# A change to a kernel

A Trainium2 kernel in Tile. Each change is traced through the code before it is run; then its result is given, and at the end why.

## The inputs

From the reference program:

~~~python
kernel_name = 'mk_prb_d2_jaxref_r4_862a79'
~~~

The reference program's inputs, by name, type and shape:

~~~text
L0_attn_x: float32 [2, 2048, 256]
L0_attn_Wqa: float32 [256, 64]
L0_attn_Wqb: float32 [64, 256]
L0_attn_Wkva: float32 [256, 32]
L0_attn_Wkvb: float32 [32, 128]
L0_attn_Wout: float32 [256, 256]
L0_attn_bout: float32 [256]
L0_ffn_Wg: float32 [256, 8]
L0_ffn_W_in: float32 [8, 256, 1024]
L0_ffn_W_out: float32 [8, 512, 256]
L1_attn_key_param: float32 [1, 32, 256]
L1_attn_Wq: float32 [256, 256]
L1_attn_bq: float32 [256]
L1_attn_Wk: float32 [256, 256]
L1_attn_bk: float32 [256]
L1_attn_Wv: float32 [256, 256]
L1_attn_bv: float32 [256]
L1_attn_Wo: float32 [256, 256]
L1_attn_bo: float32 [256]
L1_ffn_gate_w: float32 [8, 256]
L1_ffn_lb_bias: float32 [8]
L1_ffn_expert_gate_w: float32 [8, 128, 256]
L1_ffn_expert_up_w: float32 [8, 128, 256]
L1_ffn_expert_down_w: float32 [8, 256, 128]
L1_ffn_shared_gate_w: float32 [256, 256]
L1_ffn_shared_up_w: float32 [256, 256]
L1_ffn_shared_down_w: float32 [256, 256]
~~~

## The kernel

This version passes the check below. Parts that the changes do not touch are left out, as marked.

~~~python
from contextlib import ExitStack
from itertools import cycle
import numpy as np
import concourse.bass as bass
import concourse.bass_types as bass_types
import concourse.tile as tile
from concourse import mybir
from concourse.masks import make_identity
from concourse._compat import with_exitstack
F32 = mybir.dt.float32
I32 = mybir.dt.int32
F32R = mybir.dt.float32r
# ... lines 13 to 16 left out
PSUM = bass.MemoryType.PSUM
DRAM = bass.MemoryType.DRAM
B, S, E = 2, 2048, 256
NT = B * S
P = 128
NTILE = NT // P
NE = 8
CAP = 1280
CAP0 = 1152
NSLOT = NE * CAP
# ... lines 27 to 29 left out
ROW = E + 2
# ... lines 31 to 33 left out
C_TRI, C_UP, C_REV, C_BASE, C_INVK, C_BLK, C_BLK4, C_KB, C_END = 0, 128, 256, 264, 272, 304, 336, 340, 341
# ... lines 35 to 45 left out
    def __init__(self):
        self.tasks, self.rings = [], []
    def ring(self, n):
        self.rings.append([n, []])
        return self.rings[-1]
    def hold(self, ring):
        h = Plan.Hold()
        h.ring, h.users = ring, []
        return h
    def add(self, eng, ns, f, after=(), new=(), use=(), lag=0, rank=0, sub=0):
        t = Plan.Task()
        t.eng, t.ns, t.f, t.after, t.new, t.lag, t.rank, t.sub = eng, ns, f, list(after), list(new), lag, rank, sub
# ... lines 58 to 73 left out
        ready = [t for t in self.tasks if t.left == 0]
# ... lines 75 to 106 left out
        assert all(t.end is not None for t in self.tasks)
class Pinned:
    def __init__(self, tc, eng):
        self.tc, self.eng = tc, eng
# ... lines 111 to 113 left out
def bc(ap, axis, shape):
    return ap.unsqueeze(axis).broadcast_to(shape)
# ... lines 116 to 123 left out
):
    nc = tc.nc
    V, A, G, PE, SP = nc.vector, nc.scalar, nc.gpsimd, nc.tensor, nc.sync
    keep = ctx.enter_context(tc.tile_pool(name="keep", bufs=1))
    dram = ctx.enter_context(tc.tile_pool(name="dram", bufs=1, space=DRAM))
    buf = dram.tile([NSLOT, ROW], F32, name="buf")
    oe = dram.tile([2 * NT, E], F32, name="oe")
    x1 = dram.tile([NT + P, E], F32, name="x1")
# ... lines 132 to 140 left out
    tri = cst_sb[:, C_TRI:C_TRI + P]
# ... lines 142 to 144 left out
    invk = cst_sb[:, C_INVK:C_INVK + NPAT]
    ident = keep.tile([P, P], F32, name="ident")
# ... lines 147 to 156 stand in the diff
    meta = keep.tile([P, 2, NTILE, 2], F32, name="meta")
    gate_sb = meta[:, :, :, 1]
    most = keep.tile([P, 1], F32, name="most")
    longer = keep.tile([P, 1], I32, name="longer")
    def layernorm_steps(pool, xs, mean, rstd, tiles, pin=lambda ins: ins, newton=None):
# ... lines 162 to 203 left out
    def top2_steps(p, p2, key, kmx, oh, val, n, pin=lambda ins: ins):
# ... lines 205 to 220 left out
    csp = cctx.enter_context(tc.tile_pool(name="csp", bufs=1, side="right"))
    cs_sb = csp.tile([P, 2, S], F32, name="cs_sb")
    low = csp.tile([P, NT], F32, name="low")
    cs_flat = cs_sb.rearrange("p i s -> p (i s)")
    NW_E = 2 * 2 * FF + 4 * E
    w0 = [(v[:, 0:4 * FF].rearrange("p (c f) -> p c f", c=2), v[:, 4 * FF:NW_E].rearrange("p (c e) -> p c e", c=4))
          for v in (cs_flat, low)]
# ... lines 228 to 262 stand in the diff
            pin(PE.matmul(*args, **kw))
        def flip(*args):
            pin(PE.transpose(*args))
        def sdma(*args):
            pin(SP.dma_start(*args))
# ... lines 268 to 271 left out
        G.iota(number, pattern=[[0, 2], [P, NTILE]], base=0, channel_multiplier=1)
        G.tensor_copy(meta[:, :, :, 0], number)
        V.tensor_copy(sel16, bc(ident[0:16, 0:16], 1, [16, 8, 16]))
        for g in range(4):
            r0 = 64 - 64 * (g % 2) + 2 * (g // 2)
# ... lines 277 to 279 left out
        def clean_k(i):
            for g in range(4):
                pin(A.activation(ksl[i][:, g].rearrange("p (a n) -> p a n", n=P), bc(ones, 1, [P, 4, P]), AF.Copy,
                                 scale=onecol[:, g:g + 1]))
        st = [{} for _ in range(8)]
        cs16 = {}
        def load_tables(blk):
            cs16[blk] = xgp.tile([P, 2, 512], F32, tag="xt", name="cs16")
# ... lines 288 to 294 stand in the diff
        def fetch(grp):
            st[grp]["x"] = xgp.tile([P, 4, E], F32, tag="xg", name="xg")
# ... lines 297 to 299 left out
        def keep_rows(grp):
            sdma(xnd[512 * grp:512 * grp + 512].rearrange("(c p) d -> p c d", p=P), st[grp]["x"])
        def start_sum(grp):
            sdma(x1[512 * grp:512 * grp + 512], x[512 * grp:512 * grp + 512])
# ... lines 304 to 328 stand in the diff
            ropes["n"] += 1
            pin(V.tensor_tensor(tt[:n], ps[:n], cs_sb[:n, :, pcol:pcol + 512], ALU.mult))
            return tt[:n]
# ... lines 332 to 337 left out
        def rope_low(tt, hi):
            n = tt.shape[0]
            at = 2048 + 512 * (ropes["n"] % 2)
            lo = scr[:n, at:at + 512].bitcast(F32R)
            pin(G.tensor_tensor(lo, tt[:, 0], hi.bitcast(F32), ALU.subtract))
            return lo
        kss, qs, vas = {}, {}, {}
# ... lines 345 to 347 left out
            return rope_products(64, wkv16[64:96, 0:4], wkv16[64:96, 4:8], k_src(b, blk), 512 * blk)
        def make_v(b, blk, eng):
# ... lines 350 to 356 stand in the diff
            cast(eng, va[:, 4 * blk:4 * blk + 4, :, 0:16], pv)
        def write_k(b, blk, part, r):
            sdma(kd[4 * b + blk][:, r::2], bc(part.bitcast(F32), 1, [64, 2, 512]))
# ... lines 360 to 364 left out
        def q_products(jp):
            b, qb, t = jp // 8, jp // 2 % 4, jp % 2 * 2
# ... lines 367 to 375 left out
        parts, mts, mrs = {}, {}, {}
        def half(g):
            return slice(64 * (g % 2), 64 * (g % 2) + 64)
        def maxima(j, i, kb):
            qb = j // 4 % 4
            if (i, kb) == (0, 0):
                parts[j] = atp.tile([P, 4, 4, 4], F32, tag="part", bufs=3, name="part")
            ks, q = kss[j // 16, kb], qs[j]
# ... lines 384 to 390 stand in the diff
                    mm(sc[:, h, :n], lhsT=q[half(g), g, P * i:P * i + P], rhs=ks[half(g), g, :n],
# ... lines 392 to 399 stand in the diff
            nm = atp.tile([P, 4, 4], F32, tag="nm", name="nm")
            pin(V.tensor_reduce(nm, parts[j][:, :, :, 0:qb + 1], AX.X, ALU.max, negate=True))
            mh = atp.tile([P, 4, 4], F32R, tag="mh", name="mh")
            pin(V.tensor_copy(mh, nm))
            by_rows = lambda v: v.rearrange("p i (b a) -> p i a b", a=2)
            mts[j] = atp.tile([P, 4, 8], F32, tag="mt", name="mt")
            rows = mts[j].rearrange("p i (a b s) -> p i a b s", a=2, b=2)
# ... lines 407 to 433 stand in the diff
            last = 4 * (j // 4 % 4) + 3
            lo = max(0, c - last + 3) * P
            n = 512 - lo
            if c == 0:
                avs[j] = psav.tile([P, 512], F32, tag="av", name="av")
# ... lines 439 to 442 left out
        def normalize(j, stage):
# ... lines 444 to 453 left out
            if stage == 2:
                if t == 1:
# ... lines 456 to 462 stand in the diff
                    mm(po[:, i], lhsT=atts[bq][:, u, c0:c0 + P], rhs=wout_sb[:, u], start=u == 0, stop=u == 1)
            if i0 == 0:
                xos[bq] = xgp.tile([P, 4, E], F32, tag="xg", name="xo")
            pin(V.tensor_tensor(xos[bq][:, i0:i0 + 2], po, bc(bout_sb, 1, [P, 2, E]), ALU.add))
        def add_sum(bq):
            pin(G.dma_start(x1[0:NT].rearrange("(t p) d -> p t d", p=P)[:, 4 * bq:4 * bq + 4], xos[bq], accum_op=ALU.add))
        rt = {}
        NK = 2 * NTILE
        def route_choose():
            shp = [P, NTILE, NE]
            for n in "ab":
                rt[n] = xgp.tile([P, 2, NK * NE], F32, tag="xg", name="r" + n)
            ex, key = (rt["b"][:, 0, NTILE * NE * i:NTILE * NE * i + NTILE * NE].rearrange("p (t e) -> p t e", e=NE)
# ... lines 476 to 484 left out
            def shares():
                pin(V.tensor_reduce(mx, ex, AX.X, ALU.add))
                pin(V.reciprocal(rs, mx))
                pin(V.tensor_tensor(lgs, ex, bc(rs, 2, shp), ALU.mult))
# ... lines 489 to 495 stand in the diff
            pin(V.tensor_copy(ek, ps[:, 1].rearrange("p (k e) -> p e k", e=NE)))
            pin(V.tensor_copy(rt["b"][:, 1], ps[:, 0]))
        def route_place():
            ohf = rt["a"][:, 0].rearrange("p (k e) -> p k e", e=NE)
            tot, cum, before = rt["a"][:, 1], rt["b"][:, 0], rt["b"][:, 1]
# ... lines 501 to 523 left out
            def gates():
                pin(V.tensor_tensor(gate_sb, rt["val"], kp.rearrange("p (k t) -> p k t", k=2), ALU.mult))
                pin(V.tensor_tensor(mx, gate_sb[:, 0], gate_sb[:, 1], ALU.add))
                pin(V.tensor_scalar(mx, mx, 1e-9, None, ALU.max))
                pin(V.reciprocal(rs, mx))
# ... lines 529 to 536 stand in the diff
                    sdma(wout_sb[32 * g + 16 * i:32 * g + 16 * i + 16], wout[32 * g:32 * g + 16, i:4:2])
            sdma(bout_sb, bout.broadcast_to([P, E]))
# ... lines 539 to 558 left out
        exs = {}
# ... lines 560 to 563 left out
                    exs["ps"] = psex.tile([P, 2, 256], F32, tag="ex", name="ext")
# ... lines 565 to 568 left out
            pin((A.copy if eng == "A" else V.tensor_copy)(inTx[i % 2][:, :, 0:n], exs["ps"][:, :, 0:n]))
# ... lines 570 to 574 left out
                    exs["ps"] = psex.tile([P, 2, 256], F32, tag="ex", name="exh")
# ... lines 576 to 581 left out
            pin((A.copy if eng == "A" else V.tensor_copy)(ag[i % 2][:, :, f, 0:n], exs["ps"][:, :, 0:n]))
# ... lines 583 to 588 left out
        def ex_down(i):
            e, c0, m = steps_in[i]
            def mul(c, f):
                if (c, f) == (0, 0):
                    exs["ps"] = psex.tile([P, 2, E], F32, tag="ex", name="exy")
                mm(exs["ps"][:, c], lhsT=ag[i % 2][:, 0, f, P * c:P * c + P], rhs=w0[e % 2][1][:, f], start=f == 0, stop=f == 3)
            return [(4 * 256 / 2.4 + 2, lambda c=c, f=f: mul(c, f)) for c in range(m) for f in range(4)]
        def ex_scaled(i, c, eng):
            gate = xsr[:, i % 3, c, E + 1:E + 2]
            if eng == "A":
                pin(A.activation(ysx[:, c], exs["ps"][:, c], AF.Copy, scale=gate))
            else:
                pin(V.tensor_scalar(ysx[:, c], exs["ps"][:, c], gate, None, ALU.mult))
        def ex_places(i):
            m = steps_in[i][2]
            exs["to"] = atp.tile([P, 2], I32, tag="tox", name="tox")
            pin(G.tensor_copy(exs["to"][:, 0:m], xsr[:, i % 3, 0:m, E]))
        def ex_send(i, c):
            pin(G.indirect_dma_start(x1[:], bass.IndirectOffsetOnAxis(ap=exs["to"][:, c:c + 1], axis=0), ysx[:, c], None,
                                     compute_op=ALU.add))
        blk = lambda b, qb: [16 * b + 4 * qb + t for t in range(4)]
        pairs = lambda u, v: [j for uv in zip(u, v) for j in uv]
        order = ([0, 1, 4, 2, 5, 3, 6, 7] + blk(0, 2) + pairs(blk(0, 3), blk(1, 0))
# ... lines 612 to 619 stand in the diff
        def on(eng, dur, ready=0):
            T[eng] = max(T[eng], ready) + dur
            return T[eng] + HOP
        def pe(mode, dur, ready=0):
            mode = FULL.get(mode, mode)
            dur += SWITCH * (mode != model["mode"])
            model["mode"] = mode
            return on("PE", dur, ready)
        def sooner(ready, a, v):
            return "A" if max(T["A"], ready) + a <= max(T["V"], ready) + v else "V"
        def later(eng, dur, ready, f, then=None, rank=1):
            jobs.append([rank, len(jobs) + model["n"], eng, dur, ready, f, then])
            model["n"] += 1
        def flush():
            now, done = T["PE"], False
            for job in sorted(jobs, key=lambda z: z[:2]):
# ... lines 636 to 638 left out
                if eng == "AV":
# ... lines 640 to 642 left out
                    dur, g = dur[eng == "V"], f
# ... lines 644 to 651 left out
                if then:
                    then(end + (LAND if eng == "S" else 0))
                done = True
# ... lines 655 to 661 stand in the diff
            return len(r) - 1
        def give(r, i, t):
            r[i] = t
# ... lines 665 to 672 stand in the diff
        def width(j, c):
            return 512 - P * max(0, c - nch(j) + 4)
        w_main = lambda j, c: 0.3 + 0.7 * width(j, c) / 512
# ... lines 676 to 678 left out
        for j in order:
            main_at[j], unit_at[j] = p, u
# ... lines 681 to 687 stand in the diff
            both_done = at.setdefault(("xd", grp), [])
            both_done.append(t)
# ... lines 690 to 692 left out
        def start_fetch(grp):
# ... lines 694 to 708 left out
                go(0, t)
            later("S", 2 * ISSUE, 0, lambda: fetch(grp), landed, 2)
# ... lines 711 to 738 stand in the diff
            t = use2(1720, "r%d" % n, 0, lambda: box.update(tt=products()))
            free2.append(on("V", 1220, t))
            at["tt"] = INF
            def summed(t):
                def high(t):
                    def low_(t):
                        at["tt"] = t
                        done(box, 1, t)
# ... lines 747 to 753 stand in the diff
                at.setdefault(("w",) + key, []).append(t)
                if len(at[("w",) + key]) == 2:
# ... lines 756 to 758 left out
        def p_keys(b, kb):
# ... lines 760 to 765 left out
            rope(64, lambda: k_products(b, kb), lambda box, r, t: later(
                "S", ISSUE, t, lambda: write_k(b, kb, box["lo" if r else "hi"], r), landed))
# ... lines 768 to 778 stand in the diff
                for j in (2 * jp, 2 * jp + 1):
                    waiting[j] = t
# ... lines 781 to 785 left out
        def q_loads():
            while at["q_next"] < len(order):
                s = at["q_next"]
                j = order[s]
                if j not in waiting or (s >= NQS and when("done", order[s - NQS]) == INF):
                    return
                t = max(waiting[j], 0 if s < NQS else when("done", order[s - NQS]))
                at["q_next"] += 1
                later("S", 2 * ISSUE, t, lambda j=j, s=s: load_q(j, qsl[s % NQS]), lambda t, j=j: at.update({("q", j): t}))
        def p_route():
# ... lines 796 to 798 left out
            def count():
                def run():
                    t = use2(1720, "o", 0, route_count)
                    free2.append(on("V", 2000, t))
                    more = route_place()
                    def go2(k, t):
                        if k == len(more):
                            give(xg, ia, t)
                            give(xg, ib, t)
# ... lines 808 to 814 stand in the diff
                    at["choose"] = t
# ... lines 816 to 823 left out
        for s, j in enumerate(order):
            b, qb = j // 16, j // 4 % 4
# ... lines 826 to 837 left out
        for grp in range(2, 8):
            add_group(grp, GRP0 + GRPN * (grp - 2))
            want(("g", grp), GRP0 + GRPN * (grp - 2) + 1, lambda grp=grp: when("low", grp), 300, lambda grp=grp: p_logits(grp))
        for grp in range(2):
# ... lines 842 to 864 left out
        for due, _, ready, dur, f in natural:
# ... lines 866 to 872 left out
        adds = []
        def p_project(bq, i0):
            if i0 == 0:
                at["xoi", bq] = take(xg)
            t = use2(1720, "p", 0, lambda: project(bq, i0))
# ... lines 878 to 884 stand in the diff
                _, dur, f, then = adds.pop(0)
# ... lines 886 to 890 left out
        def scatter():
            if "routed" not in at or at["routed"] > T["PE"] or scat["ti"] == NTILE:
                return
            now = T["PE"]
# ... lines 895 to 917 left out
        pieces = [("t", 0, 0)] + [("h", 0, f) for f in range(4)]
# ... lines 919 to 921 left out
        ex = {"pos": 0, "left": []}
# ... lines 923 to 937 left out
        def do_ex():
# ... lines 939 to 963 left out
            else:
                ends = []
                def scaled(t):
                    ends.append(t)
                    if len(ends) == m:
                        at["exf"] = max(ends)
                        later("G", 200, max(ends), lambda: ex_places(i), placed, 1)
                def placed(t):
                    load_ahead(i + 3)
                    for c in range(m):
                        adds.append((t, 1550, lambda c=c: ex_send(i, c), lambda t: at.update({"ys": t})))
                for c in range(m):
                    evacuate(370, max(t, at.get("ys", 0)), lambda eng, c=c: ex_scaled(i, c, eng), scaled)
                at["ys"] = INF
# ... lines 978 to 1000 stand in the diff
                    q_loads()
        def k_free(b, kb):
# ... lines 1003 to 1008 left out
        def keys_back():
            for n in range(NKS, 8):
                b, kb = n // 4, n % 4
# ... lines 1012 to 1014 left out
        def do_values():
# ... lines 1016 to 1018 left out
            ready = max(when("es", j, c, 0), when("es", j, c, 1), at.get("av", 0) if c == 0 else 0, when("v", j // 16, c // 4))
# ... lines 1020 to 1023 left out
            if c == nch(j) - 1:
# ... lines 1025 to 1028 left out
                def scaled(t):
                    if j % 2:
                        later("V", 710, t, lambda: normalize(j, 2), lambda t: j % 4 == 3 and projects.append(
                            [j // 4, 0, t]), 0)
# ... lines 1033 to 1046 stand in the diff
            pos["u"] += 1
            if pos["u"] == len(units) or units[pos["u"]][0] != j:
                negate_max(j)
                at["neg", j] = on("V", 750)
                flips.append(j)
# ... lines 1052 to 1096 stand in the diff
                        projects.pop(0)
                    else:
                        projects[0][1] = 2
                    p_project(bq, i0)
                yield t - now + late, t, go
        for i in range(3):
# ... lines 1103 to 1124 stand in the diff
        idle = ones.bitcast(BF16)
        def product():
# ... lines 1127 to 1129 left out
        idle_for, idles = 0, 0
        while pos["av"] < len(avq) or jobs or projects or adds or scat["ti"] < NTILE or ex["pos"] < len(pieces) or not at.get("r0"):
# ... lines 1132 to 1142 left out
            else:
                t1 = min(events) if events else T["PE"] + 500
                if pos["av"] == 0:
# ... lines 1146 to 1152 stand in the diff
            if not prep and not at.get("w0") and at.get("tt", INF) <= T["PE"]:
                at["w0"] = 1
# ... lines 1155 to 1189 left out
        at = spare["at"]
# ... lines 1191 to 1206 left out
    with tc.tile_pool(name="moe", bufs=2) as mp, tc.tile_pool(name="moeh", bufs=3) as hp, \
            tc.tile_pool(name="moetp", bufs=2, space=PSUM) as mtp, \
            tc.tile_pool(name="moepy", bufs=2, space=PSUM) as mpy, \
            tc.tile_pool(name="moeps", bufs=2, space=PSUM) as mps:
# ... lines 1211 to 1217 left out
            to = mp.tile([P, m], I32, tag="to", bufs=4, name="to")
# ... lines 1219 to 1226 left out
                    tp = mtp.tile([P, 512], F32, tag="tp", name="tp")
# ... lines 1228 to 1245 left out
                py = mpy.tile([P, E], F32, tag="py", name="py")
# ... lines 1247 to 1249 left out
                ys = hp.tile([P, E], F32, tag="ys", bufs=6, name="ys")
# ... lines 1251 to 1254 left out
        last = bass_types.dram_disjoint_views(x1[:], 3)
# ... lines 1256 to 1272 left out
                more = mp.tile([P, 1, ROW], F32, tag="more", name="more")
# ... lines 1274 to 1281 left out
    l1x = ctx.enter_context(tc.tile_pool(name="l1x", bufs=1))
# ... lines 1283 to 1286 left out
    scale = l1x.tile([P, NTILE, NE], F32, name="scale")
    with tc.tile_pool(name="l1a", bufs=2) as lp, \
            tc.tile_pool(name="l1c", bufs=1) as lc, \
            tc.tile_pool(name="l1ps", bufs=1, space=PSUM) as lps:
        R = 4 * H1
        NK = 2 * NTILE
# ... lines 1293 to 1295 left out
        TOP = NPAT // 2
# ... lines 1297 to 1318 left out
            ps = lps.tile([P, 512], F32, tag="po", name="small")[:, 0:NPAT]
# ... lines 1320 to 1328 left out
            ps = lps.tile([P, 512], F32, tag="tp", bufs=2, name="big")
# ... lines 1330 to 1334 left out
        ps = lps.tile([P, H1, NPAT], F32, tag="tp", bufs=2, name="big")
# ... lines 1336 to 1341 left out
        ps = lps.tile([P, H1, 16], F32, tag="tp", bufs=2, name="big")
        for ic in range(2):
            PE.matmul(ps, lhsT=keysR[:, ic], rhs=sq["wv"][:, ic], start=ic == 0, stop=False)
        PE.matmul(ps, lhsT=ones[0:1], rhs=bv_sb, start=False, stop=True)
# ... lines 1346 to 1382 left out
                def take(st=st):
                    pV.tensor_tensor(xs, xs, st["at"], ALU.add)
# ... lines 1385 to 1450 left out
                pV.tensor_tensor(scale[:, 4 * grp:4 * grp + 4], st["lg"][:, 0:4 * NE].rearrange("p (i e) -> p i e", e=NE),
                                 bc(lb_sb, 1, [P, 4, NE]), ALU.add)
# ... lines 1453 to 1466 left out
        def activate(after, hold, st, first, ps="ps", tag="h", new=(), use=()):
# ... lines 1468 to 1541 left out
                pV.tensor_copy(tot, st["ps"][:, 1].rearrange("p (k e) -> p e k", e=NE))
# ... lines 1543 to 1554 left out
                pV.tensor_tensor(ke(tot), st["ps"][:, 0].rearrange("p (k e) -> p k e", e=NE),
                                 cum.rearrange("p e k -> p k e"), ALU.add)
# ... lines 1557 to 1645 left out
                        st["xg"] = lp.tile([P, 2, 512], F32, tag="xg", bufs=1, name="xg")
# ... lines 1647 to 1650 left out
                        st["to"] = lp.tile([P, 4], I32, tag="to", bufs=4, name="to")
# ... lines 1652 to 1819 left out
                pV.tensor_tensor(x_sb[:, 16 * b + h], x_sb[:, 16 * b + h], st["po"], ALU.add)
# ... lines 1821 to 1846 left out
        order = [(b, c) for b in range(2) for c in range(4)]
        for n, (b, c) in enumerate(order):
            sparsemax(b, c, flipped[order[n - NZ]] if n >= NZ else [placed["gates"]] if n == NZ - 1 else [])
# ... lines 1850 to 1867 left out
        for grp in range(NG):
# ... lines 1869 to 1880 left out
                to = lp.tile([P, 4], I32, tag="to", bufs=4, name="to")
                A.copy(to, rows[:, :, E])
                xg = lp.tile([P, 2, 512], F32, tag="xg", bufs=1, name="xg")
# ... lines 1884 to 1981 left out
    cst = np.zeros((P, C_END), f)
# ... lines 1983 to 1999 left out
    cos, sin, cst = _constants(np)
# ... lines 2001 to 2027 left out
def kernel(**inputs):
# ... lines 2029 to 2033 left out
    for name, a in _layout(_np, {k: _np.asarray(v) for k, v in inputs.items()}).items():
        a = _np.ascontiguousarray(a)
        arrays[f"in_{name}_dram"] = a
        args[name] = nc.dram_tensor(f"in_{name}_dram", a.shape, mybir.dt.from_np(a.dtype), kind="ExternalInput").ap()
# ... lines 2038 to 2042 left out
~~~

## The check

Each version is built for the chip and then run in the instruction-level simulator with its race detector on. The run must end, and the outputs must be finite and agree with the reference within bounds. A version can fail by a data race, a semaphore race, a deadlock, NaN or inf, wrong values, a read of memory that it has not written, or a refusal by the build. The simulator fills memory that was never written with NaN and refuses most reads of bytes that still belong to an earlier tile. Tile gives a tile its slot at its first write; tiles of one tag take their slots in the order in which the code first writes them, while other ready work may be reordered; a deadlock over slots is found when the kernel is built.

## Change 1, to the kernel above

~~~diff
--- before.py
+++ after.py
@@ -147,10 +147,6 @@
     make_identity(nc, ident)
     ones = keep.tile([P, P], F32, name="ones")
     G.memset(ones, 1.0)
-    ident_bf = keep.tile([P, P], BF16, name="ident_bf")
-    G.tensor_copy(ident_bf, ident)
-    tri_bf = keep.tile([P, P], BF16, name="tri_bf")
-    G.tensor_copy(tri_bf, tri)
     mean_sb = keep.tile([P, NTILE], F32, name="mean_sb")
     rstd_sb = keep.tile([P, NTILE], F32, name="rstd_sb")
     idx_sb = keep.tile([P, 2, NTILE], I32, name="idx_sb")
@@ -228,35 +224,61 @@
     rows0 = (low, cs_flat)[NIN % 2][:, 0:CAP0 // P * ROW].rearrange("p (c d) -> p c d", d=ROW)
     inTx = [cs_flat[:, NW_E + 512 * i:NW_E + 512 * i + 512].rearrange("p (c n) -> p c n", c=2) for i in range(2)]
     ysx = low[:, NW_E:NW_E + 512].rearrange("p (i e) -> p i e", i=2)
-    NSC = 2
+    NSLOT2 = 3
     with ExitStack() as actx:
         attw = actx.enter_context(tc.tile_pool(name="attw", bufs=1))
         vap = actx.enter_context(tc.tile_pool(name="vap", bufs=2))
         atp = actx.enter_context(tc.tile_pool(name="atp", bufs=2))
-        esp = actx.enter_context(tc.tile_pool(name="esp", bufs=4))
+        esp = actx.enter_context(tc.tile_pool(name="esp", bufs=6))
         xgp = actx.enter_context(tc.tile_pool(name="xgp", bufs=2))
-        ps2 = actx.enter_context(tc.tile_pool(name="ps2", bufs=2, space=PSUM))
-        pssc = actx.enter_context(tc.tile_pool(name="pssc", bufs=NSC, space=PSUM))
+        ps2 = [actx.enter_context(tc.tile_pool(name=f"ps2{i}", bufs=1, space=PSUM)) for i in range(NSLOT2)]
         psex = actx.enter_context(tc.tile_pool(name="psex", bufs=1, space=PSUM))
         psav = actx.enter_context(tc.tile_pool(name="psav", bufs=1, space=PSUM))
+        identh = attw.tile([P, 2, P], BF16, name="identh")
+        G.memset(identh, 0.0)
+        for h in range(2):
+            for r in range(2):
+                hp = slice(64 * h, 64 * h + 64)
+                G.tensor_copy(identh[hp, r, 64 * r:64 * r + 64], ident[hp, hp])
         wq16 = attw.tile([64, 2, 16, 16], F32, name="wq16")
         wkv16 = attw.tile([96, 12, 16], F32, name="wkv16")
         wout_sb = attw.tile([P, 2, E], F32, name="wout_sb")
         bout_sb = attw.tile([P, E], F32, name="bout_sb")
-        zero = attw.tile([P, E + 1], F32, name="zero")
-        zero0 = attw.tile([P, ROW], F32, name="zero0")
+        zero = attw.tile([P, ROW], F32, name="zero")
         lgs = attw.tile([P, NTILE, NE], F32, name="lgs")
+        trih = attw.tile([P, 2, P], BF16, name="trih")
+        trif = lgs.rearrange("p t e -> p (t e)").rearrange("p (r m) -> p r m", r=2)
+        for h in range(2):
+            A.dma_start(trif[64 * h:64 * h + 64], cst[:, C_TRI:C_TRI + P].rearrange("(r p) m -> p r m", p=64))
+        G.tensor_copy(trih, trif)
         sel16 = attw.tile([16, 8, 16], F32, name="sel16")
         onecol = attw.tile([P, 4], F32, name="onecol")
-        NKS, NQS, NES, NXG = 5, 4, 4, 2
-        scr = attw.tile([P, 6 * 512], F32, name="scr")
+        NKS, NQS, NES, NXG = 5, 4, 6, 2
+        agx = attw.tile([P, 4096], F32, name="agx")
+        scr = agx[:, 0:6 * 512]
         ropes = {"n": 0}
         xsr = attw.tile([P, 3, 2, ROW], F32, name="xsr")
-        ag = [attw.tile([P, 2, 4, 256], F32, name="ag0"), scr[:, 0:2048].rearrange("p (z f n) -> p z f n", z=2, f=4)]
+        ag = [agx[:, 2048 * i:2048 * i + 2048].rearrange("p (z f n) -> p z f n", z=2, f=4) for i in range(2)]
         ksl = [attw.tile([P, 4, 512], F32R, name=f"ks{i}") for i in range(NKS)]
         qsl = [attw.tile([P, 4, 512], F32R, name=f"q{i}") for i in range(NQS)]
         qd = [dram.tile([P, 4, 512], F32, name=f"qd{i}") for i in range(16)]
         kd = [dram.tile([64, 4, 512], F32, name=f"kd{i}") for i in range(8)]
+        class Slots:
+            def __init__(self, n):
+                self.t, self.taken, self.last = [0] * n, [], 0
+            def take(self):
+                i = min((t, i) for i, t in enumerate(self.t))[1]
+                self.t[i] = 10 ** 9
+                self.taken.append(i)
+                return i
+            def append(self, t):
+                self.t[self.taken.pop(0)] = self.last = t
+            def at(self, k):
+                return sorted(self.t)[k]
+        free2 = Slots(NSLOT2)
+        def tile2(shape, name):
+            i = free2.take()
+            return ps2[i].tile(shape, F32, tag=f"ps2{i}", name=name)
         def pin(ins):
             return tc.keep_in_program_order(ins)
         def mm(*args, **kw):
@@ -288,7 +310,7 @@
             for i, ap in enumerate((cos, sin)):
                 sdma(cs16[blk][0:16, i], ap[0:16, 512 * blk:512 * blk + 512])
         def tables(blk):
-            ps = ps2.tile([P, 2, 512], F32, tag="ps2", name="cs128")
+            ps = tile2([P, 2, 512], "cs128")
             for i in range(2):
                 mm(ps[:, i], lhsT=sel16.rearrange("k a b -> k (a b)"), rhs=cs16[blk][0:16, i], start=True, stop=True)
             pin(A.copy(cs_sb[:, :, 512 * blk:512 * blk + 512], ps))
@@ -304,25 +326,25 @@
         def cast(eng, dst, src):
             pin((A.copy if eng == "A" else V.tensor_copy)(dst, src))
         def normed(grp, engs):
-            tp = ps2.tile([P, 2, 512], F32, tag="ps2", name="tp")
+            tp = tile2([P, 2, 512], "tp")
             xnT = st[grp]["xnT"] = xgp.tile([P, 2, 512], F32, tag="xt", name="xnT")
             for dc in range(2):
                 for i in range(4):
                     flip(tp[:, dc, P * i:P * i + P], st[grp]["x"][:, i, P * dc:P * dc + P], ident)
                 cast(engs[dc], xnT[:, dc], tp[:, dc])
         def lows(grp):
-            ps = ps2.tile([P, 512], F32, tag="ps2", name="lw")
+            ps = tile2([P, 512], "lw")
             for dc in range(2):
                 mm(ps[:96 + NE], lhsT=wa_sb[:, dc], rhs=st[grp]["xnT"][:, dc], start=dc == 0, stop=dc == 1)
             pin(A.copy(low[:96 + NE, 512 * grp:512 * grp + 512], ps[:96 + NE]))
         def logits(grp):
-            tp = ps2.tile([P, 4, NE], F32, tag="ps2", name="tpl")
+            tp = tile2([P, 4, NE], "tpl")
             for i in range(4):
                 c0 = 512 * grp + P * i
                 flip(tp[:, i], low[96:96 + NE, c0:c0 + P], ident[96:96 + NE, 96:96 + NE])
             pin(V.tensor_copy(lgs[:, 4 * grp:4 * grp + 4], tp))
         def rope_products(n, wA, wB, src, pcol):
-            ps = ps2.tile([P, 2, 512], F32, tag="ps2", name="pab")
+            ps = tile2([P, 2, 512], "pab")
             mm(ps[:n, 0], lhsT=wA, rhs=src, start=True, stop=True)
             mm(ps[:n, 1], lhsT=wB, rhs=src, start=True, stop=True)
             tt = scr[:, 0:1024].rearrange("p (i n) -> p i n", i=2)
@@ -350,7 +372,7 @@
             if blk == 0:
                 vas[b] = vap.tile([P, 16 * 68 + 16], F32, tag="va", name=f"va{b}")
                 pin(G.memset(vas[b], 1.0))
-            pv = ps2.tile([P, 4, 4, 16], F32, tag="ps2", name="pv")
+            pv = tile2([P, 4, 4, 16], "pv")
             for i in range(4):
                 mm(pv[:, i], lhsT=k_src(b, blk)[:, P * i:P * i + P], rhs=wkv16[64:96, 8:12], start=True, stop=True)
             va = vas[b][:, 0:16 * 68].rearrange("p (c g d) -> p c g d", g=4, d=17)
@@ -384,7 +406,7 @@
             n = 512 if kb < qb else P * (i + 1)
             tiles = []
             for pair in range(2):
-                sc = ps2.tile([P, 2, 512], F32, tag="ps2", name="s1")
+                sc = tile2([P, 2, 512], "s1")
                 tiles.append(sc)
                 for h in range(2):
                     g = 2 * pair + h
@@ -392,8 +414,9 @@
                        start=True, stop=kb < qb)
             for pair, sc in enumerate(tiles):
                 if kb == qb:
-                    for h in range(2):
-                        mm(sc[:, h, n - P:n], lhsT=ident_bf, rhs=tri_bf, start=False, stop=True)
+                    for r in range(2):
+                        for h in range(2):
+                            mm(sc[:, h, n - P:n], lhsT=identh[half(h), r], rhs=trih[half(h), r], start=False, stop=r == 1)
                 pin(V.tensor_reduce(parts[j][:, i, 2 * pair:2 * pair + 2, kb], sc[:, :, :n], AX.X, ALU.max))
         def negate_max(j):
             qb = j // 4 % 4
@@ -407,27 +430,29 @@
             pin(V.tensor_copy(rows[..., 0], by_rows(mh.bitcast(F32))))
             pin(V.tensor_tensor(rows[..., 1], by_rows(nm), by_rows(mh.bitcast(F32)), ALU.subtract))
         def flip_max(j, eng):
-            tp = ps2.tile([8, 512], F32, tag="ps2", name="mtT")
+            tp = tile2([8, 512], "mtT")
             for i in range(4):
                 flip(tp[:, P * i:P * i + P], mts[j][:, i], ident)
-            mrs[j] = atp.tile([8, 512], F32R, tag="mr", name="mr")
+            mrs[j] = atp.tile([8, 512], F32R, tag="mr", bufs=1, name="mr")
             cast(eng, mrs[j], tp)
         def place_max(j):
             for a in range(2):
-                r0 = 64 - 64 * a
-                sdma(qs[j][r0:r0 + 4, a::2].bitcast(F32), bc(mrs[j][4 * a:4 * a + 4].bitcast(F32), 1, [4, 2, 512]))
+                r0 = 64 * a
+                sdma(qs[j][r0:r0 + 4, 1 - a::2].bitcast(F32), bc(mrs[j][4 * a:4 * a + 4].bitcast(F32), 1, [4, 2, 512]))
         ess, avs, t3s, t3cs, rcs, atts, xos = {}, {}, {}, {}, {}, {}, {}
-        def score(j, c, g):
+        def score(j, c, pair):
             b, qb = j // 16, j // 4 % 4
             lo = max(0, c - 4 * qb) * P
             n = 512 - lo
-            if g % 2 == 0:
-                ess[j, c, g // 2] = esp.tile([P, 2, 512], F32, tag="es", name="es")
-            es = ess[j, c, g // 2]
-            sc = pssc.tile([P, 512], F32, tag="sc", name="sc")
-            mm(sc[:, :n], lhsT=kss[b, c // 4][:, g, c % 4 * P:c % 4 * P + P], rhs=qs[j][:, g, lo:512], start=True, stop=True)
-            pin(A.activation(es[:, g % 2, :n], sc[:, :n], AF.Exp, scale=0.25))
-            if c >= 4 * qb and g % 2 == 1:
+            es = ess[j, c, pair] = esp.tile([P, 2, 512], F32, tag="es", name="es")
+            sc = tile2([P, 2, 512], "sc")
+            for r in range(2):
+                for h in range(2):
+                    g = 2 * pair + (h ^ r)
+                    mm(sc[:, h, :n], lhsT=kss[b, c // 4][half(h), g, c % 4 * P:c % 4 * P + P], rhs=qs[j][half(h), g, lo:512],
+                       start=r == 0, stop=r == 1)
+            pin(A.activation(es[:, :, :n], sc[:, :, :n], AF.Exp, scale=0.25))
+            if c >= 4 * qb:
                 pin(G.affine_select(es[:, :, 0:P], es[:, :, 0:P], pattern=[[0, 2], [1, P]], compare_op=ALU.is_ge,
                                     fill=0.0, base=0, channel_multiplier=-1))
         def values(j, c):
@@ -456,7 +481,7 @@
                     atts[j // 4] = atp.tile([P, 2, 512], F32, tag="att", name="att")
                 pin(V.transpose(atts[j // 4][:, t // 2], t3cs[j // 2].rearrange("p a s d -> p (a s d)")))
         def project(bq, i0):
-            po = ps2.tile([P, 2, E], F32, tag="ps2", name="po")
+            po = tile2([P, 2, E], "po")
             for i in range(2):
                 c0 = P * (i0 + i)
                 for u in range(2):
@@ -489,7 +514,7 @@
             return [less_max, shares] + top2_steps(lgs, ex, key, mx, oh, val, NTILE, pin)
         def route_count():
             ohf = rt["a"][:, 0]
-            ps = ps2.tile([P, 2, NK * NE], F32, tag="ps2", name="before")
+            ps = tile2([P, 2, NK * NE], "before")
             mm(ps[:, 0], lhsT=up, rhs=ohf, start=True, stop=True)
             mm(ps[:, 1], lhsT=ones, rhs=ohf, start=True, stop=True)
             ek = rt["a"][:, 1].rearrange("p (e k) -> p e k", e=NE)
@@ -529,8 +554,8 @@
                 pin(V.tensor_tensor(gate_sb, gate_sb, bc(rs, 1, [P, 2, NTILE]), ALU.mult))
             return [running, place, slots, gates]
         def clear(b, i):
-            z, n = (zero0, ROW) if b is buf else (zero, b.shape[1])
-            sdma(b[512 * i:512 * i + 512].rearrange("(a p) d -> p a d", a=4), bc(z[:, 0:n], 1, [P, 4, n]))
+            n = b.shape[1]
+            sdma(b[512 * i:512 * i + 512].rearrange("(a p) d -> p a d", a=4), bc(zero[:, 0:n], 1, [P, 4, n]))
         def load_out_weights():
             for g in range(4):
                 for i in range(2):
@@ -612,8 +637,8 @@
                  + blk(1, 1) + blk(1, 2) + blk(1, 3))
         nch = lambda j: 4 * (j // 4 % 4) + 4
         INF = 10 ** 9
-        HOP, SWITCH, ISSUE, LAND = 150, 100, 620, 2300
-        FULL = dict.fromkeys(("t", "l", "p", "f", "m", "o"), "sc")
+        HOP, SWITCH, ISSUE, LAND = 150, 200, 620, 2300
+        FULL = dict.fromkeys(("t", "l", "p", "f", "o"), "sc")
         T = dict.fromkeys(("PE", "V", "A", "G", "S"), 0)
         model = {"mode": "", "scores": 0.0, "maxima": 0.0, "n": 0}
         jobs = []
@@ -655,7 +680,7 @@
             return done
         def ring(n):
             return [0] * n
-        free2, free_sc, free_es = ring(2), ring(NSC), ring(NES)
+        free_es = ring(NES)
         xg, xt = ring(NXG), ring(NXG)
         def take(r):
             r.append(None)
@@ -665,8 +690,9 @@
         def can(r, n):
             return INF if r[-n] is None else r[-n]
         def use2(dur_pe, mode, ready, f):
+            ready = max(ready, free2.at(0))
             f()
-            return pe(mode, dur_pe, max(ready, free2[-2]))
+            return pe(mode, dur_pe, ready)
         at = {}
         when = lambda *k: at.get(k, INF)
         prep = []
@@ -681,7 +707,7 @@
             p += sum(w_main(j, c) for c in range(nch(j)))
             u += sum(w_unit(j, i, kb) for i in range(4) for kb in range(j // 4 % 4 + 1))
             unit_end[j] = u
-        scs = [(j, c, g) for j in order for c in range(nch(j)) for g in range(4)]
+        scs = [(j, c, g) for j in order for c in range(nch(j)) for g in range(2)]
         avq = [(j, c) for j in order for c in range(nch(j))]
         pos = {"sc": 0, "av": 0, "u": 0}
         def x_done(grp, t):
@@ -711,28 +737,28 @@
         def p_normed(grp):
             i = take(xt)
             ends, engs = [], []
-            t = max(T["PE"], free2[-2]) + 900
+            t = max(T["PE"], free2.at(0)) + 900
             for dc in range(2):
                 engs.append(sooner(t - 450 * (1 - dc), 590, 690))
                 ends.append(on(engs[dc], 590 if engs[dc] == "A" else 690, t - 450 * (1 - dc)))
             t = use2(900, "t", 0, lambda: normed(grp, engs))
             free2.append(max(ends))
-            at["xt", grp] = free2[-1]
+            at["xt", grp] = free2.last
             st[grp]["xt"] = i
             x_done(grp, t)
         def p_lows(grp):
             t = use2(1720, "l", 0, lambda: lows(grp))
             free2.append(on("A", 590, t))
-            at["low", grp] = free2[-1]
+            at["low", grp] = free2.last
             give(xt, st[grp]["xt"], t)
         def p_logits(grp):
             t = use2(300, "g", 0, lambda: logits(grp))
             free2.append(on("V", 190, t))
-            at["lg", grp] = free2[-1]
+            at["lg", grp] = free2.last
         def p_tables(b):
             t = use2(1720, "c", 0, lambda: tables(b))
             free2.append(on("A", 1000, t))
-            at["cs", b] = free2[-1]
+            at["cs", b] = free2.last
             give(xt, cs16["ring", b], t)
         def rope(n, products, done):
             box = {}
@@ -747,7 +773,7 @@
                     done(box, 0, t)
                     later("G", 1270, t, lambda: box.update(lo=rope_low(box["tt"], box["hi"])), low_)
                 later("A", 610, t, lambda: box.update(hi=rope_high(box["tt"])), high)
-            later("G", 1270, free2[-1], lambda: pin(G.tensor_tensor(box["tt"][:, 0], box["tt"][:, 0], box["tt"][:, 1], ALU.add)),
+            later("G", 1270, free2.last, lambda: pin(G.tensor_tensor(box["tt"][:, 0], box["tt"][:, 0], box["tt"][:, 1], ALU.add)),
                   summed)
         def both(key, f):
             def landed(t):
@@ -768,11 +794,11 @@
         def k_load(b, kb, t):
             later("S", 2 * ISSUE, t, lambda: load_k(b, kb, ksl[(4 * b + kb) % NKS]), lambda t: at.update({("k", b, kb): t}))
         def p_values(b, kb):
-            t = max(T["PE"], free2[-2]) + 900
+            t = max(T["PE"], free2.at(0)) + 900
             eng = sooner(t, 400, 410)
             t = use2(900, "v", 0, lambda: make_v(b, kb, eng))
             free2.append(on(eng, 410, t))
-            at["v", b, kb] = free2[-1]
+            at["v", b, kb] = free2.last
         waiting = {}
         def p_queries(jp):
             def loads(t):
@@ -808,7 +834,7 @@
                             at["routed"] = t
                         else:
                             later("V", (4500, 2400, 3000, 1200)[k], t, more[k], lambda t: go2(k + 1, t - HOP))
-                    go2(0, free2[-1])
+                    go2(0, free2.last)
                 prep.insert(0, (-1, lambda: at["choose"], 1720, run))
             def go(k, t):
                 if k == len(steps):
@@ -878,7 +904,7 @@
             free2.append(on("V", 700, t))
             if i0 == 2:
                 at["atts"] -= 1
-                adds.append((free2[-1], 1100, lambda: add_sum(bq), lambda t: give(xg, at["xoi", bq], t)))
+                adds.append((free2.last, 1100, lambda: add_sum(bq), lambda t: give(xg, at["xoi", bq], t)))
         def accumulate():
             now = T["PE"]
             if adds and max(adds[0][0], at.get("sum", INF), T["G"]) <= now:
@@ -978,23 +1004,21 @@
                 if c0 + m == CAP0 // P:
                     weights_ahead(e + 2)
         def scores_at(now):
-            j, c, g = scs[pos["sc"]]
-            return max(now, when("m", j), can(free_es, NES) if g % 2 == 0 else 0, free_sc[-NSC])
+            j, c, pair = scs[pos["sc"]]
+            return max(now, when("m", j), can(free_es, NES), free2.at(0))
         def do_scores():
-            j, c, g = scs[pos["sc"]]
+            j, c, pair = scs[pos["sc"]]
             ready = scores_at(0)
-            score(j, c, g)
+            score(j, c, pair)
             w = width(j, c)
-            if g % 2 == 0:
-                take(free_es)
-            t = pe("sc", max(60, 234 * w // 512), ready)
-            free_sc.append(on("A", 175 + 420 * w // 512, t))
-            if g % 2 == 1:
-                at["es", j, c, g // 2] = free_sc[-1]
-            if c >= nch(j) - 4 and g % 2 == 1:
-                at["es", j, c, g // 2] = on("G", 410, free_sc[-1])
+            take(free_es)
+            t = pe("s", max(120, 468 * w // 512), ready)
+            free2.append(on("A", 175 + 840 * w // 512, t))
+            at["es", j, c, pair] = free2.last
+            if c >= nch(j) - 4:
+                at["es", j, c, pair] = on("G", 410, free2.last)
             pos["sc"] += 1
-            if g == 3:
+            if pair == 1:
                 model["scores"] += w_main(j, c)
                 if c == nch(j) - 1:
                     at["done", j] = t
@@ -1033,14 +1057,13 @@
                 later("G", 620, e, lambda: normalize(j, 1), scaled, 0)
         def do_maxima():
             j, i, kb = units[pos["u"]]
+            frees = free2.at(0), free2.at(1)
             maxima(j, i, kb)
             masked = kb == j // 4 % 4
             n = P * (i + 1) if masked else 512
-            ts = []
-            for pair in range(2):
-                ts.append(pe("s", max(60, 235 * n // 512), max(when("q", j), when("k", j // 16, kb), free2[-2 + pair])))
+            ts = [pe("s", max(60, 235 * n // 512), max(when("q", j), when("k", j // 16, kb), frees[pair])) for pair in range(2)]
             if masked:
-                ts = [pe("m", 110), pe("m", 110)]
+                ts = [pe("s", 110), pe("s", 110)]
             for t in ts:
                 free2.append(on("V", 150 + 1070 * n // 512, t))
             model["maxima"] += w_unit(j, i, kb)
@@ -1052,45 +1075,58 @@
         flips = []
         def do_flip():
             j = flips.pop(0)
-            t = max(T["PE"], free2[-2]) + 450
+            t = max(T["PE"], free2.at(0)) + 450
             eng = sooner(t, 590, 680)
             t = use2(450, "f", 0, lambda: flip_max(j, eng))
             free2.append(on(eng, 590 if eng == "A" else 680, t))
-            later("S", 2 * ISSUE, free2[-1], lambda: place_max(j), lambda t: at.update({("m", j): t}), 0)
-        LEAD, MOST, EXB, SWX = 3.0, 14.0, 0, 100
+            later("S", 2 * ISSUE, free2.last, lambda: place_max(j), lambda t: at.update({("m", j): t}), 0)
+        LEAD, MOST, EXB, SWX, RUN, ALONE, JOIN, IDLE, GAIN = 4.0, 16.0, -110, 175, 3, 130, 320, 70, 5800
+        all_scores = sum(w_main(j, c) for j in order for c in range(nch(j)))
+        def av_ready(n):
+            j, c = avq[n]
+            t = max(when("es", j, c, 0), when("es", j, c, 1), at.get("av", 0) if c == 0 else 0, when("v", j // 16, c // 4))
+            if c == nch(j) - 1 and j % 4 == 1 and at.get("atts", 0) == 2:
+                t = INF
+            return t
         def candidates():
-            now = T["PE"]
-            sw = lambda mode: SWX * (mode != model["mode"])
+            now, mode = T["PE"], model["mode"]
+            sw = lambda m: SWX * (m != mode)
             if pos["sc"] < len(scs):
                 t = scores_at(now)
-                yield t - now + sw("sc") - (150 if T["A"] < now + 300 else 0), t, do_scores
+                yield t - now + sw("s") - (IDLE if T["A"] < now + 300 else 0), t, do_scores
             if pos["av"] < len(avq):
-                j, c = avq[pos["av"]]
-                t = max(now, when("es", j, c, 0), when("es", j, c, 1), at.get("av", 0) if c == 0 else 0,
-                        when("v", j // 16, c // 4))
-                if c == nch(j) - 1 and j % 4 == 1 and at.get("atts", 0) == 2:
-                    t = INF
-                yield t - now + sw("av"), t, do_values
+                n = pos["av"]
+                t = max(now, av_ready(n))
+                more = 0
+                while n + more < len(avq) and more < RUN and av_ready(n + more) <= t + 870 * more:
+                    if more and avq[n + more][1] == 0:
+                        break
+                    more += 1
+                few = 0 if mode == "av" or more >= RUN or avq[n][1] == nch(avq[n][0]) - 1 else ALONE
+                yield t - now + sw("av") + few, t, do_values
             if flips:
-                t = max(now, when("neg", flips[0]), free2[-2])
+                t = max(now, when("neg", flips[0]), free2.at(0))
                 yield t - now + sw("sc") - 400, t, do_flip
             if pos["u"] < len(units):
                 j, i, kb = units[pos["u"]]
                 slack = (main_at[j] - model["scores"]) - (unit_end[j] - model["maxima"]) - LEAD
-                t = max(now, when("q", j), when("k", j // 16, kb), free2[-2])
-                t2 = max(t, free2[-1] - 230)
+                t = max(now, when("q", j), when("k", j // 16, kb), free2.at(0))
+                t2 = max(t, free2.at(1) - 230)
                 late = -600 if slack < 1 else 0 if slack < MOST else 900
-                yield t2 - now + sw("s") + late, t, do_maxima
+                join = JOIN if mode == "av" and late < 900 else 0
+                yield t2 - now + sw("s") + late - join, t, do_maxima
             for k, (due, ready, dur, f) in enumerate(prep[:1]):
-                t = max(now, ready(), free2[-2] if dur else 0)
+                t = max(now, ready(), free2.at(0) if dur else 0)
                 late = -500 if due - model["maxima"] < 2 else -100 if due - model["maxima"] < 9 else FILL
                 yield t - now + late, t, lambda k=k: prep.pop(k)[3]()
             if ex["pos"] < len(pieces):
                 t = max(now, ex_ready())
-                yield t - now + sw("sc") + EXB, t, do_ex
+                s0 = at.setdefault("ex0", model["scores"]) if t < INF else 0
+                ahead = ex["pos"] / len(pieces) - (model["scores"] - s0) / (all_scores - s0 + 1)
+                yield t - now + sw("sc") + EXB + GAIN * ahead, t, do_ex
             if projects:
                 bq, i0, ready = projects[0]
-                t = max(now, ready, 0 if i0 else can(xg, NXG), free2[-2])
+                t = max(now, ready, 0 if i0 else can(xg, NXG), free2.at(0))
                 late = -300 if now > ready + 15000 else 100
                 def go():
                     if i0:
@@ -1103,22 +1139,21 @@
             clean_q(i)
         prefetch()
         prefetch()
-        pin(G.memset(zero[:, 0:E], 0.0))
-        pin(G.memset(zero[:, E:E + 1], 1e6))
-        pin(G.memset(zero0, 0.0))
-        pin(G.tensor_scalar(zero0[:, E:E + 1], meta[:, 0, 0, 0:1], float(NT), None, ALU.add))
+        pin(G.memset(zero, 0.0))
+        pin(G.tensor_scalar(zero[:, E:E + 1], meta[:, 0, 0, 0:1], float(NT), None, ALU.add))
         for i in range(NKS):
             later("A", 2560, 2000 + 5000 * i, lambda i=i: clean_k(i), None, 2)
         for i in range(3, NQS):
             later("G", 2000, 3000 * i, lambda i=i: clean_q(i), None, 2)
         later("S", 9 * ISSUE, 40000, load_out_weights, None, 2)
-        later("S", ISSUE, 48000, lambda: sdma(x1[NT:NT + P], zero0[:, 0:E]), None, 2)
+        later("S", ISSUE, 48000, lambda: sdma(x1[NT:NT + P], zero[:, 0:E]), None, 2)
         for grp in range(8):
             later("S", ISSUE, 130000 + 12000 * grp, lambda grp=grp: start_sum(grp), lambda t: at.update({"sum": max(t, at.get("sum", 0))}), 2)
         for i in range(2 * NT // 512):
             later("S", ISSUE, 340000 + 40000 * i, lambda i=i: clear(oe, i), None, 2)
         for e in range(NE):
             later("S", 5 * ISSUE, 320000 + 60000 * e, lambda e=e: copy_matrices(e), None, 2)
+        later("G", 200, 320000, lambda: pin(G.memset(zero[:, E:E + 1], 1e6)), None, 2)
         for i in range(NSLOT // 512):
             later("S", ISSUE, 12000 + 5500 * i, lambda i=i: clear(buf, i), None, 2)
             later("S", ISSUE, 340000 + 40000 * i, lambda i=i: clear(buf1, i), None, 2)
@@ -1146,7 +1181,7 @@
                     idle_for += t1 - T["PE"]
                     while idle_for > 160:
                         idle_for -= 160
-                        if (not free2[-1] and idles < 48) or (when("low", 1) < INF and not pos["u"]):
+                        if (not free2.last and idles < 48) or (when("low", 1) < INF and not pos["u"]):
                             idles += 1
                             product()
                 T["PE"] = t1
~~~

### Trace

**1. Hunks in order.**
- The keep pool loses `ident_bf` and `tri_bf`.
- `pssc` goes. `ps2` becomes three one-buffer pools. `esp` goes from 4 to 6 buffers.
- `identh`, `trih` and `trif` are new. `zero` and `zero0` merge. `scr` and both `ag` become views of `agx`.
- `Slots` and `tile2` replace `ps2.tile`, in `tables`, `normed`, `lows`, `logits`, `rope_products`, `make_v`, `maxima`, `flip_max`, `project`, `route_count`.
- `maxima`: the mask matmul is split over `r` and `h`.
- `flip_max`: `mr` gets `bufs=1`. `place_max`: rows and slots are exchanged.
- `score`: one call per pair, four half-array matmuls and one exp.
- `clear`: one zero tile, with a late memset of column E to 1e6.
- The rest is the planner's model: `free2`, `free_es`, scores, costs, candidates.

**2. PSUM space.** Before: 2 x 2 banks (`ps2`) + 2 (`pssc`) + 1 + 1 = 8. After: 3 pools x one [P,2,512] fp32 tile = 6, + `psex` 1 + `psav` 1 = 8. It fits exactly.

**3. SBUF space.** `es` grows by 2 x 4096 = +8192. `mr` gives -2048. `scr` 12288 + `ag0` 8192 become `agx` 16384, so -4096. One zero tile goes, about -1030. `identh` and `trih` add 1024, and the removed bf16 pair gives -512. The net is about +1.5 KiB per partition. Several pools' tiles are in left-out lines, so no total can be formed; this stays a small residual risk.

**4. Does the new mask matmul add tri exactly once?** `identh[hp, r, 64*r:64*r+64]` copies the diagonal block `ident[hp, hp]`, so row 64h+p of `identh[.., r]` is 1 at column 64r+p. `trif[64h+p, r, m]` is loaded from `cst` as tri[64r+p, m]: [64,2,128] on both sides. The product for r=0 gives output rows 0..63 = tri rows 0..63 and zeros elsewhere; r=1 gives rows 64..127. The sum is tri, in each bank h. Both operands are bf16 on the same 64 partitions. `start=False` accumulates on the first matmul's columns. Values agree with the old single matmul.

**5. Row tiles and banks in maxima.** The Trainium skill's PSUM page warns that two row tiles may not write one bank at once. Bank h of `sc` gets the main matmul on `half(g)` with g = 2*pair+h, so row tile h. The mask matmuls for that bank use `half(h)`, the same row tile. Bank 0 sees only rows 0..63, bank 1 only rows 64..127. No collision.

**6. Does score compute the right head?** Bank h, r=0: slot 2*pair+h, half h. r=1: slot 2*pair+(1-h), again half h. The old code contracted all 128 rows of slot g. Is the missing half of slot g lost? `maxima` takes the row maximum from `half(g)` alone, and `kd` holds 64 rows by 4 parts (hi, lo, hi, lo), 16x4 = 64 rows per head, which points to the whole score lying in `half(g)`. The other half gets the `onecol` rows from `clean_k` and the max rows from `place_max`. `load_k` and `load_q` are left out, so this reading rests on those printed lines.

**7. Are the max rows where r=1 reads them?** `place_max` now writes `mrs[4a:4a+4]` at `r0 = 64*a`, slots `1-a::2`. For bank h, slot 1-h at rows 64h..64h+3 holds parity h maxima (a=h). The ones: `r0 = 64 - 64*(g%2) + 2*(g//2)` with g = 2*pair+1-h gives 64h+2*pair. Row order in `mts` is a, b, s, so rows 2*pair and 2*pair+1 are the high and remainder of head 2*pair+h. Try pair=1, h=0: slot 3, r0=2, rows 2,3 of mrs[0:4], a=0, b=1: head 2. Correct. With h=1, pair=0: slot 0, r0=64, mrs[4:6]: head 1. Correct. The exchange in `place_max` and that in `score` match.

**8. Score's banks and flags.** Bank h is written only by row tile h in both r. r=0 has start, r=1 does not, and no other start falls into that bank between. The exp reads [P,2,n] and writes `es[:, :, :n]`; `values` keeps head order h. The causal select on `es[:, :, 0:P]` covers both heads, as before.

**9. Slots bookkeeping.** First trips: t=[0,0,0]; `take` picks 0 and sets 10**9; `append` pops that slot and sets its end time. `maxima` takes two, say 1 and 2, then appends twice in the same order. `frees` is read before the takes. `use2` reads `at(0)` before f(). Each action appends as many times as it takes: `p_normed` 1, rope 1, flip 1, score 1. `min` never picks a 10**9 slot while one of three is free, so the two `maxima` tiles lie in different pools. The reader of each tile is issued in the same function, so a single-buffer pool is released by earlier code. Whether the idle `product` names a tile of `ps2` is left out.

**10. es ring.** `NES` is 6 and `esp` has 6; one `take` per pair, two per (j,c). `values` needs both pairs of one chunk, and 6 hold three chunks. No stall over slots.

**11. `mr` with one buffer.** Could a second flip be traced before `place_max` of the first? It is possible if flips pile up. The cast for j' would then wait for the DMA of j on SP. That DMA needs `mr` of j, already cast, and the q slot, already loaded. It does not need the second cast. A stall, with no cycle visible.

**12. `agx` overlap.** `ag[0]` now shares columns 0..2047 with `scr`, and `ag[1]` 2048..4095 covers the `lo` parts. Does a rope still use them? The expert weights overwrite `cs_flat` and `low`, gated by `not prep and ... at.get("tt", INF) <= T["PE"]`, so ropes have finished. The last `lo` DMA is queued after `tt`, yet `ag[1]` waits for step 1, behind weight loads and step 0's turn and hidden pieces. The old `ag[1]` lay on `scr[:, 0:2048]` under the same gate.

**13. `zero` with two meanings.** Clears of `buf` need column E = `meta[:, 0, 0, 0:1]` + NT: 20 of them, ready 12000 to 116500. The memset to 1e6 is ready at 320000, clears of `buf1` at 340000 on. `oe` and `x1` read only columns 0..E-1. The write after the DMA reads is ordered by dependencies. Trace order rests on the planner: 20 µs margin on G and about 200 µs after `buf`. A late G job could give `buf1` wrong fillers, but nothing printed holds G that long.

**14. `trif` on `lgs`.** `trih` is copied from it before `logits` writes `lgs`; the overlap is one tile, so the order is tracked. A DMA from the Activation queue into SBUF is legal.

**15. Planner end.** `scs` has two pairs per chunk and `pair == 1` counts it. The `ahead` divisor is at least 1. The `more` loop is bounded by RUN. No candidate loses its way to a finite time.

**16. Weighing.** No fault follows from the printed lines. The riskiest new access is the r=1 read of slot 1-h, closed by `sdma(qs[j][r0:r0+4, 1 - a::2]...)` with `r0 = 64 * a`. What remains is SBUF space, then the timing of the 1e6 memset. The forecast is a pass.

Verdict before the run: it passes the check (chance of passing: 80 in 100).

### Result

The version read memory that it had not written, or went out of bounds.

~~~text
RuntimeError: Attempt to read data for sbuf tensor tox_13573 (id: 1022) accessed memory that's potentially conflicting with
  - tox_13290 (line 629, id: 996)
~~~

## Trying a fix

The read of `tox_13573` touched bytes still owned by `tox_13290`, the tile named with line 629. `ex_places` writes only columns `0:m`, and `CAP0 // P` is 9, so in steps of at most two chunks an expert likely ends with m = 1. `ex_send` looks up `exs["to"]` when it is called. Both sends of an m = 2 step set `at["ys"]`, so the first one frees `ysx` and the indices while the second still waits in `adds`. The next step can then scale and call `ex_places`; the late c = 1 send reads column 1 of the new tile, never written. The candidate's new `EXB + GAIN * ahead` likely set this off by moving expert steps closer. A repair must release `ys` only with the last send. Binding the index tile alone would leave `ysx` overwritten, so the callback is the place.

~~~diff
--- before.py
+++ after.py
@@ -998,5 +998,6 @@
                     load_ahead(i + 3)
                     for c in range(m):
-                        adds.append((t, 1550, lambda c=c: ex_send(i, c), lambda t: at.update({"ys": t})))
+                        adds.append((t, 1550, lambda c=c: ex_send(i, c),
+                                     lambda t, c=c: at.update({"ys": t} if c == m - 1 else {})))
                 for c in range(m):
                     evacuate(370, max(t, at.get("ys", 0)), lambda eng, c=c: ex_scaled(i, c, eng), scaled)
~~~

`adds` is taken from its front, so c = m - 1 is the last send of a step; until then `ys` stays INF, and neither `ysx` nor `exs["to"]` can be replaced. This rests on the left-out `ex_ready` holding the down piece while `ys` is INF, which the existing `at["ys"] = INF` strongly suggests. No tile or byte is added. The remaining risk is a later fault that this stop hid, such as the 1e6 fill's timing or wrong values. A pass is likely. Chance of passing: 79 in 100.

The patched version passed the check.

The pass shows that the check finds no read of unwritten index bytes once `ys` waits for the last send; the patched version was not run on a chip. That left-out `ex_ready` honours `ys` was a guess, which the pass supports but does not show. The patch cures the fault and keeps the change whole. It gives up scaling the next step while a last send is pending. `exs["to"]` stays one shared name, so it relies on that gate.

## Why change 1 failed

The rule, from the check: in most reads, bytes of an earlier tile may not be read through a new tile that has not written them. A plan in which several sends share one buffer and one name must therefore keep both until the last send is issued. Before the change no printed line protected them; likely only the order that the cost model chose did.

A chip's results would be wrong too: by the code, rows would be added at a wrong step's indices (not run).

The trace in hindsight. No step visited `ex_places`, `ex_send` or the `adds` callbacks. The diff leaves these expert-step functions and callbacks alone, but it changes when they run: `EXB` 0 to -110, `GAIN * ahead`, new costs and new slots. Step 15 checked counts, bounds and that "No candidate loses its way to a finite time", not what the new order does to shared state, and step 9 checked the bookkeeping of `free2` alone. It was assumed that any order the planner picks is safe for state shared between steps.

The same two lines, one name and a `ys` that the first send reopens, stand in the passing kernel. Had step i+1 had m=2, the same mix-up would read written but wrong indices. So step 16's "No fault follows from the printed lines" claimed too much.

Step 16's risks, space and the late 1e6 memset, did not show: the build completed, and the patched version passes with both as the change left them.

To carry over. When a change alters the costs or priorities of a planner that emits the instructions, check each shared name and each ready flag in the untouched callbacks: a step with several sends must not reopen its buffer before the last send is issued, nor lose its tile's name where the sends look it up only when they are called.
